# A new step order for the embedding and MLP pipeline, the table split moved to one engine, and a reordered load sequence

A Trainium2 kernel in raw Bass, reviewed for correctness before it was run.

## The reference

~~~python
import numpy as np
import jax
import jax.numpy as jnp
def _softmax(x, axis=-1):
    return jax.nn.softmax(x, axis=axis)
def _gelu(x):
    return jax.nn.gelu(x, approximate=True)
def _silu(x):
    return jax.nn.silu(x)
def _sigmoid(x):
    return jax.nn.sigmoid(x)
def _layernorm(x, axis=-1, eps=1e-05):
    m = jnp.mean(x, axis=axis, keepdims=True)
    v = jnp.var(x, axis=axis, keepdims=True)
    return (x - m) / jnp.sqrt(v + eps)
def _scatter_add(tgt, idx, src, axis=0):
    return tgt.at[idx].add(src)
def _segment_sum(src, seg, n):
    return jax.ops.segment_sum(src, seg, n)
kernel_name = 'mk_dlrm_tower_d1_rec_r8_ea8353'
def setup_inputs(seed: int=0):
    np.random.seed(seed)
    _w = jnp.asarray
    def _rec_inputs():
        import jax
        import jax.numpy as jnp
        _tk = jax.random.key(seed)
        ids = jnp.stack([jax.random.randint(jax.random.fold_in(_tk, 200 + f), (2048,), 0, v, jnp.int32) for f, v in enumerate([1000, 1250, 1250, 1250, 1250, 1000, 1250, 1000, 1250, 125000, 12500, 1000, 1250, 1000, 1000, 1000, 12500, 1250, 1000, 12500, 1250, 12500, 1250, 1000, 12500, 1000])], axis=1)
        tbl_0 = 0.05 * jax.random.normal(jax.random.fold_in(_tk, 500 + 0), (1000, 128), jnp.float32)
        tbl_1 = 0.05 * jax.random.normal(jax.random.fold_in(_tk, 500 + 1), (1250, 128), jnp.float32)
        tbl_2 = 0.05 * jax.random.normal(jax.random.fold_in(_tk, 500 + 2), (1250, 128), jnp.float32)
        tbl_3 = 0.05 * jax.random.normal(jax.random.fold_in(_tk, 500 + 3), (1250, 128), jnp.float32)
        tbl_4 = 0.05 * jax.random.normal(jax.random.fold_in(_tk, 500 + 4), (1250, 128), jnp.float32)
        tbl_5 = 0.05 * jax.random.normal(jax.random.fold_in(_tk, 500 + 5), (1000, 128), jnp.float32)
        tbl_6 = 0.05 * jax.random.normal(jax.random.fold_in(_tk, 500 + 6), (1250, 128), jnp.float32)
        tbl_7 = 0.05 * jax.random.normal(jax.random.fold_in(_tk, 500 + 7), (1000, 128), jnp.float32)
        tbl_8 = 0.05 * jax.random.normal(jax.random.fold_in(_tk, 500 + 8), (1250, 128), jnp.float32)
        tbl_9 = 0.05 * jax.random.normal(jax.random.fold_in(_tk, 500 + 9), (125000, 128), jnp.float32)
        tbl_10 = 0.05 * jax.random.normal(jax.random.fold_in(_tk, 500 + 10), (12500, 128), jnp.float32)
        tbl_11 = 0.05 * jax.random.normal(jax.random.fold_in(_tk, 500 + 11), (1000, 128), jnp.float32)
        tbl_12 = 0.05 * jax.random.normal(jax.random.fold_in(_tk, 500 + 12), (1250, 128), jnp.float32)
        tbl_13 = 0.05 * jax.random.normal(jax.random.fold_in(_tk, 500 + 13), (1000, 128), jnp.float32)
        tbl_14 = 0.05 * jax.random.normal(jax.random.fold_in(_tk, 500 + 14), (1000, 128), jnp.float32)
        tbl_15 = 0.05 * jax.random.normal(jax.random.fold_in(_tk, 500 + 15), (1000, 128), jnp.float32)
        tbl_16 = 0.05 * jax.random.normal(jax.random.fold_in(_tk, 500 + 16), (12500, 128), jnp.float32)
        tbl_17 = 0.05 * jax.random.normal(jax.random.fold_in(_tk, 500 + 17), (1250, 128), jnp.float32)
        tbl_18 = 0.05 * jax.random.normal(jax.random.fold_in(_tk, 500 + 18), (1000, 128), jnp.float32)
        tbl_19 = 0.05 * jax.random.normal(jax.random.fold_in(_tk, 500 + 19), (12500, 128), jnp.float32)
        tbl_20 = 0.05 * jax.random.normal(jax.random.fold_in(_tk, 500 + 20), (1250, 128), jnp.float32)
        tbl_21 = 0.05 * jax.random.normal(jax.random.fold_in(_tk, 500 + 21), (12500, 128), jnp.float32)
        tbl_22 = 0.05 * jax.random.normal(jax.random.fold_in(_tk, 500 + 22), (1250, 128), jnp.float32)
        tbl_23 = 0.05 * jax.random.normal(jax.random.fold_in(_tk, 500 + 23), (1000, 128), jnp.float32)
        tbl_24 = 0.05 * jax.random.normal(jax.random.fold_in(_tk, 500 + 24), (12500, 128), jnp.float32)
        tbl_25 = 0.05 * jax.random.normal(jax.random.fold_in(_tk, 500 + 25), (1000, 128), jnp.float32)
        _rk = jax.random.fold_in(_tk, 7)
        r_bottom_output = -0.000520686 + 1.00062 * jax.random.normal(jax.random.fold_in(_rk, 101), (2048, 128), jnp.float32)
        W_top1 = 0.0456912 * jax.random.normal(jax.random.fold_in(_tk, 801), (479, 512), jnp.float32)
        W_top2 = 0.0441942 * jax.random.normal(jax.random.fold_in(_tk, 802), (512, 256), jnp.float32)
        W_top3 = 0.0625 * jax.random.normal(jax.random.fold_in(_tk, 803), (256, 1), jnp.float32)
        b_top1 = jnp.zeros((512,), jnp.float32)
        b_top2 = jnp.zeros((256,), jnp.float32)
        return (r_bottom_output, ids, tbl_0, tbl_1, tbl_2, tbl_3, tbl_4, tbl_5, tbl_6, tbl_7, tbl_8, tbl_9, tbl_10, tbl_11, tbl_12, tbl_13, tbl_14, tbl_15, tbl_16, tbl_17, tbl_18, tbl_19, tbl_20, tbl_21, tbl_22, tbl_23, tbl_24, tbl_25, W_top1, b_top1, W_top2, b_top2, W_top3)
    r_bottom_output, ids, tbl_0, tbl_1, tbl_2, tbl_3, tbl_4, tbl_5, tbl_6, tbl_7, tbl_8, tbl_9, tbl_10, tbl_11, tbl_12, tbl_13, tbl_14, tbl_15, tbl_16, tbl_17, tbl_18, tbl_19, tbl_20, tbl_21, tbl_22, tbl_23, tbl_24, tbl_25, W_top1, b_top1, W_top2, b_top2, W_top3 = _rec_inputs()
    def _L0_rec_setup():
        import jax, jax.numpy as jnp
        import numpy as np
        NUM_FEATURES = 27
        _TRIU_I, _TRIU_J = np.triu_indices(NUM_FEATURES, k=1)
        key = jax.random.key(seed)
        k1, k2 = jax.random.split(key)
        bottom_output = jax.random.normal(k1, (2048, 128), dtype=jnp.float32)
        embeddings = jax.random.normal(k2, (2048, 26, 128), dtype=jnp.float32)
        return {'bottom_output': bottom_output, 'embeddings': embeddings}
    _L0_rec_all = _L0_rec_setup()
    _L0_rec_in = {k: v for k, v in _L0_rec_all.items() if k in ()}
    del _L0_rec_all
    return {'r_bottom_output': r_bottom_output, 'ids': ids, 'tbl_0': tbl_0, 'tbl_1': tbl_1, 'tbl_2': tbl_2, 'tbl_3': tbl_3, 'tbl_4': tbl_4, 'tbl_5': tbl_5, 'tbl_6': tbl_6, 'tbl_7': tbl_7, 'tbl_8': tbl_8, 'tbl_9': tbl_9, 'tbl_10': tbl_10, 'tbl_11': tbl_11, 'tbl_12': tbl_12, 'tbl_13': tbl_13, 'tbl_14': tbl_14, 'tbl_15': tbl_15, 'tbl_16': tbl_16, 'tbl_17': tbl_17, 'tbl_18': tbl_18, 'tbl_19': tbl_19, 'tbl_20': tbl_20, 'tbl_21': tbl_21, 'tbl_22': tbl_22, 'tbl_23': tbl_23, 'tbl_24': tbl_24, 'tbl_25': tbl_25, 'W_top1': W_top1, 'b_top1': b_top1, 'W_top2': W_top2, 'b_top2': b_top2, 'W_top3': W_top3}
def reference(r_bottom_output, ids, tbl_0, tbl_1, tbl_2, tbl_3, tbl_4, tbl_5, tbl_6, tbl_7, tbl_8, tbl_9, tbl_10, tbl_11, tbl_12, tbl_13, tbl_14, tbl_15, tbl_16, tbl_17, tbl_18, tbl_19, tbl_20, tbl_21, tbl_22, tbl_23, tbl_24, tbl_25, W_top1, b_top1, W_top2, b_top2, W_top3):
    import jax
    import jax.numpy as jnp
    def _L0_rec_ref(bottom_output, embeddings):
        import jax, jax.numpy as jnp
        import numpy as np
        NUM_FEATURES = 27
        _TRIU_I, _TRIU_J = np.triu_indices(NUM_FEATURES, k=1)
        all_emb = jnp.concatenate([bottom_output[:, None, :], embeddings], axis=1)
        gram = jnp.einsum('bfd,bgd->bfg', all_emb, all_emb)
        return gram[:, _TRIU_I, _TRIU_J]
    e = jnp.stack([tbl_0[ids[:, 0]], tbl_1[ids[:, 1]], tbl_2[ids[:, 2]], tbl_3[ids[:, 3]], tbl_4[ids[:, 4]], tbl_5[ids[:, 5]], tbl_6[ids[:, 6]], tbl_7[ids[:, 7]], tbl_8[ids[:, 8]], tbl_9[ids[:, 9]], tbl_10[ids[:, 10]], tbl_11[ids[:, 11]], tbl_12[ids[:, 12]], tbl_13[ids[:, 13]], tbl_14[ids[:, 14]], tbl_15[ids[:, 15]], tbl_16[ids[:, 16]], tbl_17[ids[:, 17]], tbl_18[ids[:, 18]], tbl_19[ids[:, 19]], tbl_20[ids[:, 20]], tbl_21[ids[:, 21]], tbl_22[ids[:, 22]], tbl_23[ids[:, 23]], tbl_24[ids[:, 24]], tbl_25[ids[:, 25]]], axis=1)
    z = _L0_rec_ref(r_bottom_output, e)
    z = z.reshape(z.shape[0], -1)
    h = jnp.concatenate([z, r_bottom_output], axis=1)
    h = jnp.maximum(h @ W_top1 + b_top1, 0.0)
    h = jnp.maximum(h @ W_top2 + b_top2, 0.0)
    y = h @ W_top3
    return y
_drawn_inputs = setup_inputs
def setup_inputs(seed=0):
    import zlib
    import numpy as np
    out = dict(_drawn_inputs(seed))
    spreads = {'b_top1': (0.0, 0.1), 'b_top2': (0.0, 0.1)}
    factors = {}
    for name, (base, spread) in spreads.items():
        noise = np.random.default_rng([zlib.crc32(name.encode()), seed]).standard_normal(out[name].shape)
        drawn = base * np.exp(spread * noise) if base else spread * noise
        out[name] = jnp.asarray(drawn.astype(out[name].dtype))
    for name, factor in factors.items():
        out[name] = (out[name] * factor).astype(out[name].dtype)
    return out
~~~

## The kernel before

This version passed the check below.

~~~python
from contextlib import ExitStack
import numpy as np
import concourse.bass as bass
from concourse import mybir
F32 = mybir.dt.float32
F16 = mybir.dt.float16
BF16 = mybir.dt.bfloat16
I32 = mybir.dt.int32
ALU = mybir.AluOpType
ACT = mybir.ActivationFunctionType
P = 128
BATCH = 2048
D = 128
NTAB = 26
NF = NTAB + 1
FP = 32
TILES = BATCH // P
TB = 2
BLOCKS = TILES // TB
NB = TB * P
S = 4
Q = P // S
QB = TB * Q
UQ = 8
UNITS = Q // UQ
K = (NF - 1) // 2
FC = 9
PC = FC * K
NC = NF // FC
GW = NF + K
H1, H2 = 512, 256
V = 1000
VP = 125
VC = V // VP
SPLIT = 3
ONEHOT = [0, 5, 7, 11, 13]
X = len(ONEHOT)
GATHERED = [f for f in range(NTAB) if f not in ONEHOT]
NG = len(GATHERED)
ORDER = [0] + [f + 1 for f in GATHERED] + [f + 1 for f in ONEHOT]
def cut(total, sizes):
    out, at = [], 0
    for n in sizes:
        out.append(range(at, at + n))
        at += n
    assert at == total
    return out
ROWS = cut(NG + 1, [4] * (NG // 4) + [NG + 1 - 4 * (NG // 4)])
PICKS = [range(NG + 1 + r.start, NG + 1 + r.stop) for r in cut(X, [2, 2, X - 4])]
NR = len(ROWS)
STEPS = [("gram", 1, 0), ("rows", 0, 0), ("gram", 1, 1), ("rows", 0, 1), ("pick", 0, 0), ("rows", 0, 2),
         ("pick", 0, 1), ("rows", 0, 3), ("pick", 0, 2), ("pick", 1, 0), ("rows", 0, 4), ("pick", 1, 1), ("rows", 0, 5),
         ("gram", 0, 0), ("rows", 1, 0), ("gram", 0, 1), ("rows", 1, 1), ("dense", 1), ("rows", 1, 2),
         ("rows", 1, 3), ("dense", 2), ("rows", 1, 4), ("dense", 3), ("pick", 1, 2), ("rows", 1, 5)]
GROUP_AT = {step: n for n, step in enumerate(s for s in STEPS if s[0] in ("pick", "rows"))}
GROUPS = len(GROUP_AT)
assert GROUPS % 2 == 0
ROWS_END = [GROUP_AT["rows", t, NR - 1] + 1 for t in range(TB)]
PICKS_END = [max(GROUP_AT["pick", t, g] for g in range(len(PICKS))) + 1 for t in range(TB)]
TILE_START = [min(n for s, n in GROUP_AT.items() if s[1] == t) for t in range(TB)]
TILE_END = [max(n for s, n in GROUP_AT.items() if s[1] == t) + 1 for t in range(TB)]
MLP = 7
def pair_rows():
    rows = []
    for f in range(NF):
        for k in range(1, K + 1):
            a, b = sorted((ORDER[f], ORDER[(f + k) % NF]))
            rows.append(a * NF - a * (a + 1) // 2 + b - a - 1)
    return rows
def wait(eng, sem, value):
    if isinstance(value, int) and value <= 0:
        return
    eng.wait_ge(sem, value)
def tower(nc, bottom, idx_rows, idx_cols, tables, w1p, w1b, b1, w2, b2, w3, consts, out):
    with ExitStack() as ctx:
        def sb(name, shape, dt=F32):
            return ctx.enter_context(nc.sbuf_tensor(name, shape, dt))
        def sem(name):
            return ctx.enter_context(nc.semaphore(name))
        const = sb("const", [P, P + VC])
        ident = const[:, 0:P]
        w1p_sb = sb("w1p_sb", [PC, NC, H1])
        w1b_sb = sb("w1b_sb", [P, H1])
        w2_sb = sb("w2_sb", [P, H1 // P, H2])
        w3_sb = sb("w3_sb", [P, H2 // P])
        b1_sb = sb("b1_sb", [P, H1 // P])
        b2_sb = sb("b2_sb", [P, H2 // P])
        parts = sb("parts", [VP, X, SPLIT, VC, D], BF16)
        raw = [sb(f"raw{n}", [VP, VC, D]) for n in range(2)]
        idx = [sb(f"idx{t}", [P, NG], I32) for t in range(TB)]
        rows = [sb(f"rows{t}", [P, NG + 1, D]) for t in range(TB)]
        ids32 = [sb(f"ids32_{t}", [P, X * P], I32) for t in range(TB)]
        ids16 = [sb(f"ids16_{t}", [P, X * P], F16) for t in range(TB)]
        onehot = [sb(f"onehot{t}", [VP, VC, X * P], BF16) for t in range(TB)]
        feat = [sb(f"feat{t}", [P, Q, S, FP]) for t in range(TB)]
        gram = sb("gram", [P, NF, QB])
        pairs = sb("pairs", [PC, NC, S, QB])
        botT = sb("botT", [P, S, TB, Q])
        h1 = sb("h1", [P, H1 // P, NB])
        h2 = sb("h2", [P, H2 // P, NB])
        y = sb("y", [1, BLOCKS, NB])
        scratch = nc.dram_tensor("scratch", (BLOCKS, P, GW, QB), F32, kind="Internal").ap()
        turn_ps = ctx.enter_context(nc.psum_tensor("turn_ps", [P, 2, 4, P], F32))
        gram_ps = ctx.enter_context(nc.psum_tensor("gram_ps", [P, 2, UQ, P], F32))
        mlp_ps = ctx.enter_context(nc.psum_tensor("mlp_ps", [P, 2, 2, NB], F32))
        const_in = sem("const_in")
        weights_in = sem("weights_in")
        raw_in = [sem(f"raw_in{n}") for n in range(2)]
        part_hi = sem("part_hi")
        rest_hi = sem("rest_hi")
        part_mid = sem("part_mid")
        part_lo = sem("part_lo")
        pad_zero = sem("pad_zero")
        idx_in = [sem(f"idx_in{t}") for t in range(TB)]
        bottom_in = [sem(f"bottom_in{t}") for t in range(TB)]
        ids_in = [sem(f"ids_in{t}") for t in range(TB)]
        gathered = [[sem(f"gathered{t}_{k}") for k in range(len(ROWS))] for t in range(TB)]
        tile_open = sem("tile_open")
        group_done = sem("group_done")
        group_out = sem("group_out")
        ids_fp16 = sem("ids_fp16")
        onehot_done = sem("onehot_done")
        unit_done = sem("unit_done")
        unit_out = sem("unit_out")
        gram_stored = sem("gram_stored")
        pairs_in = [sem(f"pairs_in{c}") for c in range(NC)]
        bot_done = sem("bot_done")
        mlp_done = sem("mlp_done")
        mlp_out = sem("mlp_out")
        y_stored = sem("y_stored")
        block = ctx.enter_context(nc.Block())
        @block.sync
        def _(sp):
            def load_ids(b, t):
                T = TB * b + t
                wait(sp, ids_fp16, T - 1)
                sp.dma_start(ids32[t][:, :], idx_cols[T].to_broadcast((P, X * P))).then_inc(ids_in[t], 16)
            def load_tile(b, t):
                T = TB * b + t
                wait(sp, group_done, GROUPS * (b - 1) + ROWS_END[t])
                sp.dma_start(idx[t][:, :], idx_rows[T]).then_inc(idx_in[t], 16)
                sp.dma_start(rows[t][:, 0, :], bottom[T]).then_inc(bottom_in[t], 16)
            def store_gram(b):
                sp.wait_ge(unit_out, TB * UNITS * (b + 1))
                sp.dma_start(scratch[b, :, 0:NF, :], gram[:, :, :]).then_inc(gram_stored, 16)
                sp.dma_start(scratch[b, :, NF:GW, :], gram[:, 0:K, :]).then_inc(gram_stored, 16)
            def load_pairs(b):
                sp.wait_ge(gram_stored, 2 * 16 * (b + 1))
                sp.wait_ge(bot_done, b + 1)
                for c in range(NC):
                    for s in range(S):
                        flat = scratch[b, s * FP:(s + 1) * FP, :, :].rearrange("f g q -> (f g) q")
                        at = FC * c * (GW + 1) + 1
                        src = flat[at:at + FC * (GW + 1), :].rearrange("(f g) n -> f g n", g=GW + 1)[:, 0:K, :]
                        sp.dma_start(pairs[:, c, s, :], src).then_inc(pairs_in[c], 16)
            def store_y(first, end):
                sp.wait_ge(mlp_out, MLP * end)
                sp.dma_start(out[:, first:end, :], y[:, first:end, :]).then_inc(y_stored, 16)
            def load_raw(x):
                wait(sp, part_lo, x - 1)
                sp.dma_start(raw[x % 2][:, :, :], tables[ONEHOT[x]].rearrange("(c p) d -> p c d", p=VP))\
                    .then_inc(raw_in[x % 2], 16)
            load_tile(0, 0)
            load_raw(0)
            load_ids(0, 0)
            sp.dma_start(const[:, :], consts).then_inc(const_in, 16)
            load_raw(1)
            load_tile(0, 1)
            load_ids(0, 1)
            for dst, src in ((w1p_sb, w1p), (w1b_sb, w1b), (w2_sb, w2), (w3_sb, w3), (b1_sb, b1), (b2_sb, b2)):
                sp.dma_start(dst[:], src).then_inc(weights_in, 16)
            for x in range(2, X):
                load_raw(x)
            load_ids(1, 0)
            load_tile(1, 0)
            with sp.Fori(1, BLOCKS - 1) as i:
                load_tile(i, 1)
                store_gram(i - 1)
                load_ids(i, 1)
                load_ids(i + 1, 0)
                load_pairs(i - 1)
                load_tile(i + 1, 0)
            load_tile(BLOCKS - 1, 1)
            store_gram(BLOCKS - 2)
            load_ids(BLOCKS - 1, 1)
            load_pairs(BLOCKS - 2)
            store_gram(BLOCKS - 1)
            load_pairs(BLOCKS - 1)
            store_y(0, BLOCKS - 1)
            store_y(BLOCKS - 1, BLOCKS)
            sp.wait_ge(y_stored, 16 * 2)
        @block.gpsimd
        def _(pool):
            def gather_tile(b, t):
                pool.wait_ge(idx_in[t], 16 * (b + 1))
                wait(pool, group_done, GROUPS * (b - 1) + ROWS_END[t])
                pool.sem_inc(tile_open, 1)
                for k, group in enumerate(ROWS):
                    for j in group:
                        if j == 0:
                            continue
                        pool.indirect_dma_start(
                            rows[t][:, j, :], None, tables[GATHERED[j - 1]],
                            bass.IndirectOffsetOnAxis(ap=idx[t][:, j - 1:j], axis=0)).then_inc(gathered[t][k], 16)
            for t in range(TB):
                gather_tile(0, t)
            with pool.Fori(1, BLOCKS) as i:
                for t in range(TB):
                    gather_tile(i, t)
        @block.tensor
        def _(pe):
            def group_slot(b, n):
                wait(pe, group_out, GROUPS * b + n - 1)
            def turn_rows(b, t, k):
                n = GROUP_AT["rows", t, k]
                group_slot(b, n)
                if k == 0:
                    pe.wait_ge(bottom_in[t], 16 * (b + 1))
                loads = len([j for j in ROWS[k] if j])
                pe.wait_ge(gathered[t][k], 16 * loads * (b + 1))
                for a, j in enumerate(ROWS[k]):
                    last = pe.transpose(turn_ps[:, n % 2, a, :], rows[t][:, j, :], ident)
                last.then_inc(group_done, 1)
            def pick_rows(b, t, g):
                n = GROUP_AT["pick", t, g]
                group_slot(b, n)
                pe.wait_ge(onehot_done, TB * b + t + 1)
                for a, j in enumerate(PICKS[g]):
                    x = j - NG - 1
                    if isinstance(b, int) and t == 0:
                        pe.wait_ge(part_lo, x + 1)
                    for c in range(VC):
                        for m in range(SPLIT):
                            last = pe.matmul(turn_ps[:, n % 2, a, :], parts[:, x, m, c, :],
                                             onehot[t][:, c, x * P:(x + 1) * P],
                                             start=(c == 0 and m == 0), stop=(c == VC - 1 and m == SPLIT - 1))
                last.then_inc(group_done, 1)
            def gram_unit(b, t, u):
                T = TB * b + t
                if u == 0:
                    pe.wait_ge(group_out, GROUPS * b + TILE_END[t])
                wait(pe, unit_out, UNITS * T + u - 1)
                for r in range(UQ):
                    q = u * UQ + r
                    last = pe.matmul(gram_ps[:, u % 2, r, 0:S * NF], feat[t][:, q, :, :],
                                     feat[t][:, q, :, 0:NF], start=(r % 4 == 0), stop=True,
                                     skip_group_check=True)
                last.then_inc(unit_done, 1)
            def dense(b, layer):
                if layer == 1:
                    pe.wait_ge(bot_done, b + 1)
                    if isinstance(b, int) and b == 0:
                        pe.wait_ge(weights_in, 16 * 6)
                    for j in range(4):
                        pe.matmul(mlp_ps[:, j // 2, j % 2, :], w1b_sb[:, j * P:(j + 1) * P],
                                  botT[:, :, :, :].rearrange("d s t q -> d (s t q)"),
                                  start=(j % 2 == 0), stop=False, skip_group_check=True)
                    for c in range(NC):
                        pe.wait_ge(pairs_in[c], 16 * S * (b + 1))
                        for j in range(4):
                            last = pe.matmul(mlp_ps[:, j // 2, j % 2, :], w1p_sb[:, c, j * P:(j + 1) * P],
                                             pairs[:, c, :, :].rearrange("p s q -> p (s q)"),
                                             start=False, stop=(c == NC - 1), skip_group_check=True)
                            if c == NC - 1:
                                last.then_inc(mlp_done, 1)
                elif layer == 2:
                    for j in range(2):
                        for c in range(4):
                            if j == 0:
                                pe.wait_ge(mlp_out, MLP * b + max(2, c + 1))
                            last = pe.matmul(mlp_ps[:, j, 0, :], w2_sb[:, c, j * P:(j + 1) * P], h1[:, c, :],
                                             start=(c == 0), stop=(c == 3))
                        last.then_inc(mlp_done, 1)
                else:
                    for c in range(2):
                        pe.wait_ge(mlp_out, MLP * b + 5 + c)
                        last = pe.matmul(mlp_ps[0:1, 0, 0, :], w3_sb[:, c:c + 1], h2[:, c, :],
                                         start=(c == 0), stop=(c == 1))
                    last.then_inc(mlp_done, 1)
            def block_steps(b):
                for step in STEPS:
                    if step[0] == "pick":
                        pick_rows(b, *step[1:])
                    elif step[0] == "rows":
                        turn_rows(b, *step[1:])
                    elif step[0] == "gram" and step[1] == 0:
                        for u in (2 * step[2], 2 * step[2] + 1):
                            gram_unit(b, 0, u)
                    elif isinstance(b, int) and b == 0:
                        continue
                    elif step[0] == "gram":
                        for u in (2 * step[2], 2 * step[2] + 1):
                            gram_unit(b - 1, 1, u)
                    else:
                        dense(b - 1, step[1])
            pe.wait_ge(const_in, 16)
            pe.wait_ge(pad_zero, TB)
            block_steps(0)
            with pe.Fori(1, BLOCKS) as i:
                block_steps(i)
            for u in range(UNITS):
                gram_unit(BLOCKS - 1, 1, u)
            for layer in (1, 2, 3):
                dense(BLOCKS - 1, layer)
        @block.scalar
        def _(act):
            def group_copy(b, kind, t, k):
                n = GROUP_AT[kind, t, k]
                group = ROWS[k] if kind == "rows" else PICKS[k]
                act.wait_ge(group_done, GROUPS * b + n + 1)
                if n == TILE_START[t]:
                    wait(act, unit_done, UNITS * (TB * (b - 1) + t + 1))
                    wait(act, bot_done, b)
                act.activation(feat[t][:, :, :, group.start:group.stop].rearrange("d q s f -> d f s q"),
                               turn_ps[:, n % 2, 0:len(group), :].rearrange("d f (s q) -> d f s q", s=S),
                               ACT.Copy).then_inc(group_out, 1)
            def bottom_copy(b):
                act.wait_ge(group_out, GROUPS * (b + 1))
                for t in range(TB):
                    last = act.activation(botT[:, :, t, :], feat[t][:, :, :, 0].rearrange("d q s -> d s q"), ACT.Copy)
                last.then_inc(bot_done, 1)
            def dense_copy(b, layer):
                for j in {1: range(4), 2: range(4, 6), 3: range(6, 7)}[layer]:
                    act.wait_ge(mlp_done, MLP * b + (j // 2 * 2 + 2 if layer == 1 else j + 1))
                    if layer == 1:
                        last = act.activation(h1[:, j, :], mlp_ps[:, j // 2, j % 2, :], ACT.Relu,
                                              bias=b1_sb[:, j:j + 1])
                    elif layer == 2:
                        last = act.activation(h2[:, j - 4, :], mlp_ps[:, j - 4, 0, :], ACT.Relu,
                                              bias=b2_sb[:, j - 4:j - 3])
                    else:
                        last = act.activation(y[0:1, b, :].rearrange("p (t s q) -> p s t q", s=S, t=TB),
                                              mlp_ps[0:1, 0, 0, :].rearrange("p (s t q) -> p s t q", s=S, t=TB),
                                              ACT.Copy)
                    last.then_inc(mlp_out, 1)
            def block_steps(b):
                for step in STEPS:
                    if step[0] in ("pick", "rows"):
                        group_copy(b, *step)
                    elif step[0] == "dense" and not (isinstance(b, int) and b == 0):
                        dense_copy(b - 1, step[1])
                bottom_copy(b)
            for x in range(X):
                act.wait_ge(raw_in[x % 2], 16 * (x // 2 + 1))
                act.activation(parts[:, x, 0, :, :], raw[x % 2][:, :, :], ACT.Copy).then_inc(part_hi, 1)
                act.wait_ge(rest_hi, x + 1)
                act.activation(parts[:, x, 1, :, :], raw[x % 2][:, :, :], ACT.Copy).then_inc(part_mid, 1)
            act.wait_ge(weights_in, 16 * 6)
            block_steps(0)
            with act.Fori(1, BLOCKS) as i:
                block_steps(i)
            for layer in (1, 2, 3):
                dense_copy(BLOCKS - 1, layer)
        @block.vector
        def _(dve):
            def onehots(b, t):
                dve.wait_ge(ids_in[t], 16 * (b + 1))
                dve.tensor_copy(ids16[t][:, :], ids32[t][:, :]).then_inc(ids_fp16, 1)
                dve.wait_ge(ids_fp16, TB * b + t + 1)
                wait(dve, group_done, GROUPS * (b - 1) + PICKS_END[t])
                for c in range(VC):
                    last = dve.tensor_scalar(onehot[t][:, c, :], ids16[t][0:VP, :], const[0:VP, P + c:P + c + 1],
                                             None, ALU.is_equal)
                last.then_inc(onehot_done, 1)
            def gram_copy(T, t):
                if t == 0:
                    wait(dve, gram_stored, 16 * T)
                for u in range(UNITS):
                    dve.wait_ge(unit_done, UNITS * T + u + 1)
                    at = t * Q + u * UQ
                    for s in range(S):
                        last = dve.tensor_copy(
                            gram[s * FP:(s + 1) * FP, :, at:at + UQ].rearrange("p g q -> p q g"),
                            gram_ps[s * FP:(s + 1) * FP, u % 2, :, s * NF:(s + 1) * NF])
                    last.then_inc(unit_out, 1)
            for t in range(TB):
                dve.memset(feat[t][:, :, :, NF:FP], 0.0).then_inc(pad_zero, 1)
            dve.wait_ge(const_in, 16)
            onehots(0, 0)
            for x in range(X):
                dve.wait_ge(part_hi, x + 1)
                dve.tensor_tensor(raw[x % 2][:, :, :], raw[x % 2][:, :, :], parts[:, x, 0, :, :],
                                  ALU.subtract).then_inc(rest_hi, 1)
                dve.wait_ge(part_mid, x + 1)
                dve.wait_ge(rest_hi, x + 1)
                dve.tensor_tensor(parts[:, x, 2, :, :], raw[x % 2][:, :, :], parts[:, x, 1, :, :],
                                  ALU.subtract).then_inc(part_lo, 1)
            onehots(0, 1)
            gram_copy(0, 0)
            with dve.Fori(1, BLOCKS) as i:
                onehots(i, 0)
                gram_copy(2 * i - 1, 1)
                onehots(i, 1)
                gram_copy(2 * i, 0)
            gram_copy(TILES - 1, 1)
def kernel(**inputs):
    import concourse.bacc as bacc
    from concourse.bass_utils import run_bass_kernel_spmd
    nc = bacc.Bacc("TRN2", target_bir_lowering=False, num_devices=1)
    arrays = {}
    def given(name, a):
        a = np.ascontiguousarray(a)
        arrays[name] = a
        return nc.dram_tensor(name, a.shape, mybir.dt.from_np(a.dtype), kind="ExternalInput").ap()
    ids = np.asarray(inputs["ids"])
    w1 = np.asarray(inputs["W_top1"])
    npairs = NF * K
    bottom = given("bottom", np.asarray(inputs["r_bottom_output"]).reshape(TILES, P, D))
    idx_rows = given("idx_rows", ids[:, GATHERED].reshape(TILES, P, NG))
    idx_cols = given("idx_cols", ids[:, ONEHOT].reshape(TILES, P, X).transpose(0, 2, 1).reshape(TILES, 1, X * P))
    tables = [given(f"tbl_{f}", inputs[f"tbl_{f}"]) for f in range(NTAB)]
    w1p = given("w1p", w1[pair_rows()].reshape(NC, PC, H1).transpose(1, 0, 2))
    w1b = given("w1b", w1[npairs:])
    b1 = given("b1", np.asarray(inputs["b_top1"]).reshape(H1 // P, P).T)
    w2 = given("w2", np.asarray(inputs["W_top2"]).reshape(H1 // P, P, H2).transpose(1, 0, 2))
    b2 = given("b2", np.asarray(inputs["b_top2"]).reshape(H2 // P, P).T)
    w3 = given("w3", np.asarray(inputs["W_top3"]).reshape(H2 // P, P).T)
    consts = np.zeros((P, P + VC), np.float32)
    consts[:, 0:P] = np.eye(P)
    consts[:, P:] = np.arange(P)[:, None] + VP * np.arange(VC)[None, :]
    consts = given("consts", consts)
    out = nc.dram_tensor("out", (1, BLOCKS, NB), F32, kind="ExternalOutput").ap()
    tower(nc, bottom, idx_rows, idx_cols, tables, w1p, w1b, b1, w2, b2, w3, consts, out)
    r = run_bass_kernel_spmd(nc, [arrays], core_ids=[0])
    return r.results[0]["out"].reshape(BATCH, 1)
~~~

## The change

The change re-interleaves the PE and ScalarE steps so that each block opens with a one-hot pick, spreads the other picks between the row transposes, and ends with the last MLP layer. The hi/mid/lo bf16 split of the five small tables now runs wholly on VectorE, chained by one `split` semaphore, which leaves ScalarE free at the start. The sync queue loads ids, constants and raw tables before the weights, and loads the second tile's ids at the top of each trip so that the one-hots are ready earlier.

~~~diff
--- before.py
+++ after.py
@@ -47,12 +47,12 @@
     return out
 ROWS = cut(NG + 1, [4] * (NG // 4) + [NG + 1 - 4 * (NG // 4)])
 PICKS = [range(NG + 1 + r.start, NG + 1 + r.stop) for r in cut(X, [2, 2, X - 4])]
 NR = len(ROWS)
-STEPS = [("gram", 1, 0), ("rows", 0, 0), ("gram", 1, 1), ("rows", 0, 1), ("pick", 0, 0), ("rows", 0, 2),
-         ("pick", 0, 1), ("rows", 0, 3), ("pick", 0, 2), ("pick", 1, 0), ("rows", 0, 4), ("pick", 1, 1), ("rows", 0, 5),
-         ("gram", 0, 0), ("rows", 1, 0), ("gram", 0, 1), ("rows", 1, 1), ("dense", 1), ("rows", 1, 2),
-         ("rows", 1, 3), ("dense", 2), ("rows", 1, 4), ("dense", 3), ("pick", 1, 2), ("rows", 1, 5)]
+STEPS = [("pick", 0, 0), ("gram", 1, 0), ("rows", 0, 0), ("gram", 1, 1), ("rows", 0, 1), ("pick", 0, 1),
+         ("rows", 0, 2), ("pick", 0, 2), ("rows", 0, 3), ("pick", 1, 0), ("rows", 0, 4), ("rows", 0, 5),
+         ("pick", 1, 1), ("gram", 0, 0), ("rows", 1, 0), ("gram", 0, 1), ("rows", 1, 1), ("dense", 1),
+         ("rows", 1, 2), ("pick", 1, 2), ("rows", 1, 3), ("dense", 2), ("rows", 1, 4), ("rows", 1, 5), ("dense", 3)]
 GROUP_AT = {step: n for n, step in enumerate(s for s in STEPS if s[0] in ("pick", "rows"))}
 GROUPS = len(GROUP_AT)
 assert GROUPS % 2 == 0
 ROWS_END = [GROUP_AT["rows", t, NR - 1] + 1 for t in range(TB)]
@@ -105,11 +105,9 @@
         mlp_ps = ctx.enter_context(nc.psum_tensor("mlp_ps", [P, 2, 2, NB], F32))
         const_in = sem("const_in")
         weights_in = sem("weights_in")
         raw_in = [sem(f"raw_in{n}") for n in range(2)]
-        part_hi = sem("part_hi")
-        rest_hi = sem("rest_hi")
-        part_mid = sem("part_mid")
+        split = sem("split")
         part_lo = sem("part_lo")
         pad_zero = sem("pad_zero")
         idx_in = [sem(f"idx_in{t}") for t in range(TB)]
         bottom_in = [sem(f"bottom_in{t}") for t in range(TB)]
@@ -160,30 +158,30 @@
                 wait(sp, part_lo, x - 1)
                 sp.dma_start(raw[x % 2][:, :, :], tables[ONEHOT[x]].rearrange("(c p) d -> p c d", p=VP))\
                     .then_inc(raw_in[x % 2], 16)
             load_tile(0, 0)
-            load_raw(0)
             load_ids(0, 0)
             sp.dma_start(const[:, :], consts).then_inc(const_in, 16)
+            load_raw(0)
             load_raw(1)
             load_tile(0, 1)
             load_ids(0, 1)
+            for x in range(2, X):
+                load_raw(x)
             for dst, src in ((w1p_sb, w1p), (w1b_sb, w1b), (w2_sb, w2), (w3_sb, w3), (b1_sb, b1), (b2_sb, b2)):
                 sp.dma_start(dst[:], src).then_inc(weights_in, 16)
-            for x in range(2, X):
-                load_raw(x)
             load_ids(1, 0)
             load_tile(1, 0)
             with sp.Fori(1, BLOCKS - 1) as i:
+                load_ids(i, 1)
                 load_tile(i, 1)
                 store_gram(i - 1)
-                load_ids(i, 1)
                 load_ids(i + 1, 0)
                 load_pairs(i - 1)
                 load_tile(i + 1, 0)
+            load_ids(BLOCKS - 1, 1)
             load_tile(BLOCKS - 1, 1)
             store_gram(BLOCKS - 2)
-            load_ids(BLOCKS - 1, 1)
             load_pairs(BLOCKS - 2)
             store_gram(BLOCKS - 1)
             load_pairs(BLOCKS - 1)
             store_y(0, BLOCKS - 1)
@@ -339,13 +337,8 @@
                         group_copy(b, *step)
                     elif step[0] == "dense" and not (isinstance(b, int) and b == 0):
                         dense_copy(b - 1, step[1])
                 bottom_copy(b)
-            for x in range(X):
-                act.wait_ge(raw_in[x % 2], 16 * (x // 2 + 1))
-                act.activation(parts[:, x, 0, :, :], raw[x % 2][:, :, :], ACT.Copy).then_inc(part_hi, 1)
-                act.wait_ge(rest_hi, x + 1)
-                act.activation(parts[:, x, 1, :, :], raw[x % 2][:, :, :], ACT.Copy).then_inc(part_mid, 1)
             act.wait_ge(weights_in, 16 * 6)
             block_steps(0)
             with act.Fori(1, BLOCKS) as i:
                 block_steps(i)
@@ -377,15 +370,19 @@
                 dve.memset(feat[t][:, :, :, NF:FP], 0.0).then_inc(pad_zero, 1)
             dve.wait_ge(const_in, 16)
             onehots(0, 0)
             for x in range(X):
-                dve.wait_ge(part_hi, x + 1)
-                dve.tensor_tensor(raw[x % 2][:, :, :], raw[x % 2][:, :, :], parts[:, x, 0, :, :],
-                                  ALU.subtract).then_inc(rest_hi, 1)
-                dve.wait_ge(part_mid, x + 1)
-                dve.wait_ge(rest_hi, x + 1)
-                dve.tensor_tensor(parts[:, x, 2, :, :], raw[x % 2][:, :, :], parts[:, x, 1, :, :],
-                                  ALU.subtract).then_inc(part_lo, 1)
+                whole = raw[x % 2]
+                dve.wait_ge(raw_in[x % 2], 16 * (x // 2 + 1))
+                dve.tensor_copy(parts[:, x, 0, :, :], whole[:, :, :]).then_inc(split, 1)
+                dve.wait_ge(split, 3 * x + 1)
+                dve.tensor_tensor(whole[:, :, :], whole[:, :, :], parts[:, x, 0, :, :], ALU.subtract)\
+                   .then_inc(split, 1)
+                dve.wait_ge(split, 3 * x + 2)
+                dve.tensor_copy(parts[:, x, 1, :, :], whole[:, :, :]).then_inc(split, 1)
+                dve.wait_ge(split, 3 * x + 3)
+                dve.tensor_tensor(parts[:, x, 2, :, :], whole[:, :, :], parts[:, x, 1, :, :], ALU.subtract)\
+                   .then_inc(part_lo, 1)
             onehots(0, 1)
             gram_copy(0, 0)
             with dve.Fori(1, BLOCKS) as i:
                 onehots(i, 0)
~~~

## The check

The check is the build for the chip, then a run in the instruction-level simulator with its race detector on. The run must end, and the outputs must be finite and agree with the reference within bounds. The ways it can end:

A. it passes
B. a data race: two accesses to the same memory (SBUF, PSUM or DRAM) that nothing orders, a PSUM bank conflict among them
C. a semaphore race: a wait that different increments can meet, or an increment or clear that is not ordered with a wait and can change what the wait sees
D. deadlock or hang: instructions wait on each other for ever, whether the build finds the cycle, the simulator stops, or the run times out
E. NaN or inf turns up in an output or on the way
F. wrong values: finite, but they differ from the reference by more than the check allows
G. a read of memory that was never written or still holds another tile's data, or an access out of bounds
H. the build refuses the kernel: no space, an operand or instruction that the hardware rules do not allow, or a check of the builder such as low-precision accumulation
I. the chip stops the program with an error

## The review, before the run

**Derived counts.** The new `STEPS` gives 18 groups, still even, so `n % 2` keeps its parity across blocks. Tile 0 owns n = 0,1,2,3,4,5,6,8,9 and tile 1 owns n = 7 and 10 to 17. `ROWS_END` = [10, 18], `PICKS_END` = [6, 15], `TILE_START` = [0, 7], `TILE_END` = [10, 18]. Every step still occurs exactly once.

**turn_ps.** Each half is one bank. `wait(pe, group_out, GROUPS * b + n - 1)` guarantees that group n-2 was copied. For the new opening pick this is 18b-1, which covers n = 16 of the previous block. Safe.

**feat.** Pick (0,0) is now the first writer of `feat[0]`, and `n == TILE_START[t]` holds for it. ScalarE therefore waits for `unit_done` 4(2b-1) and `bot_done` b. Tile 1 waits for 8b at n = 7. Gram (0,·) waits for `group_out` 18b+10, and no tile 0 group has n above 9. Gram (1,·) of block b-1 waits for 18b. Safe.

**Split chain.** Per x, `split` rises to 3x+1, 3x+2 and 3x+3. Each following DVE instruction waits for exactly that value, so every same-engine read-after-write and the in-place overwrite of `whole` are ordered. `part_lo` sits on the last subtraction, and in-order DVE completion covers the two earlier parts. PE waits `part_lo >= x + 1` for all five x in tile 0's picks, which precede every tile 1 pick. `load_raw(x)` waits for `part_lo` x-1, so a raw buffer is reloaded only after its last read. `raw_in` targets are 16, 32 and 48 on buffer 0.

**Prologue deadlock.** Weights now follow `load_raw(4)`, which needs `part_lo` 3. DVE reaches that with `const_in`, `ids_in[0]` and the raw loads only. All of these are issued earlier, and DVE no longer waits on ScalarE. ScalarE then passes `weights_in` 96, and `load_tile(1, 0)` needs `group_done` 10, which comes after it. PE has no direct weights wait in block 1 because b is an expression there. It is still ordered, since ScalarE's first `group_out` follows its weights wait.

**Steady-state deadlock.** In trip i, `load_ids(i, 1)` waits for `ids_fp16` 2i, the conversion in `onehots(i-1, 1)`. That depends only on the start of PE block i-1. `load_tile(i, 1)` then needs `group_done` 18i. Block i-1 uses pairs i-2, loaded in the previous trip. Pick (0,0) needs `onehots(i, 0)`; its ids came in the previous trip, and DVE does it before `gram_copy(2i-1, 1)`, so the pick ahead of gram (1,·) closes no cycle. Pick (1,0) needs ids loaded at the top of trip i. The last trip is peeled in the same order.

**mlp_ps, the place that deserves the least trust.** Dense 3 is now last in the block, and the next dense 1 rewrites bank 0 with only a `bot_done` wait in front. `dense_copy(b-1, 3)` runs on ScalarE in block b before `bottom_copy(b)`, whose increment makes `bot_done` b+1. Dense(b,1) waits for that value, so the read is finished. In dense 3, `mlp_out` 7b+5 frees bank 0, and ScalarE's remaining read is in bank 1. Across engines, dense 3 waits for layer 2 copies that ScalarE does before rows (1,4). Its own copy waits for `mlp_done` 7b+7, already issued before the next pick. No cycle.

**pairs and botT.** `load_pairs(i-1)` follows `bot_done` i, hence all groups of block i-1. Those finish after dense(i-2,1), because rows (1,2) follows it on PE. `bottom_copy` follows `dense_copy` layer 1, so `botT` was already read.

**onehot, rows, ids, gram.** `onehot[t]` is rewritten after `group_done` 18(b-1)+6 or +15, both past the last pick. Row reloads wait for 10 or 18. `ids32[1]` is reloaded only after its conversion. Gram stores and copies keep their order.

**Numerics, shapes, build.** DVE casts fp32 to bf16 in place of ScalarE, and each remainder is still subtracted from the stored part, so three parts recover the value. All operands of the split start at partition 0. SBUF and PSUM sizes are unchanged, fewer semaphores exist, and no removed name is still used.

A 94%, B 2%, C 0.5%, D 1.5%, E 0.3%, F 0.7%, G 0.3%, H 0.5%, I 0.2%.

Forecast: A

## The result

The version passed the check.

## Which parts matter

Each of these was run through the same check:

- the change without its part at lines 51 to 54 (from `STEPS = [("gram", 1, 0), ("rows", 0, 0), ("gram", 1, 1), ("rows", 0, 1`) of the kernel before: passed the check

## Why

The run passed, so the orderings below held in the simulator. Which line carries each one is read from the code.

**The opening pick.** On PE, `pick_rows(b, 0, 0)` now precedes `gram_unit(b - 1, 1, u)`. It waits for `onehot_done` 2b+1. On VectorE, `onehots(i, 0)` precedes `gram_copy(2 * i - 1, 1)`, so the pick's one-hots never wait for the later gram units. With those two VectorE lines exchanged, VectorE would wait in `gram_copy` for `unit_done`. PE would sit at the pick, ahead of the gram units that raise it, waiting for `onehots`. That is a deadlock (not run).

**The prologue.** The weights are now issued after `load_raw(4)`, which waits for `part_lo` 3. ScalarE starts with `act.wait_ge(weights_in, 16 * 6)`, so nothing VectorE needs to reach `part_lo` 3 may come from ScalarE. The split is now wholly on VectorE. It needs `const_in`, `ids_in[0]` and `raw_in`; the ids and constants are issued before any load that waits for `part_lo`. If the constants were issued after `load_raw(2)`, the sync queue would wait for `part_lo` 1 while VectorE, ahead of its split, waited for `const_in` (not run).

**The split chain.** Each of the three later instructions waits for 3x+1, 3x+2 or 3x+3 of `split`, the value the previous one produces. The Trainium skill, page "VectorE: DVE Perf Modes", says program order alone does not make a same-engine read after a write safe, so these waits are needed. Without `dve.wait_ge(split, 3 * x + 1)`, the first subtraction would read `parts[:, x, 0, :, :]` with nothing ordering it after the copy (not run). `part_lo` sits on the instruction that has waited for 3x+3, so PE's wait for x+1 covers all three parts. The reload of `raw` waits for `part_lo` x-1, after the last reader of that buffer.

**`mlp_ps` at the block end.** Dense 3 now ends the step list. Before, later group copies followed its ScalarE copy, so in the tail `gram_unit`'s wait for `group_out` 18·7+18 = 144 also lay behind that copy. Now the copy follows the last group copy and 144 no longer covers it. What remains is `pe.wait_ge(bot_done, b + 1)`: `bottom_copy(b)` comes after `dense_copy(b - 1, 3)` in ScalarE's order. If `bottom_copy` were called before the step loop's last dense copy, `dense(BLOCKS - 1, 1)` could write bank 0 while ScalarE still read it (not run).

**Derived counts.** There are 18 groups, so `n % 2` alternates across blocks and `wait(pe, group_out, GROUPS * b + n - 1)` still guards each `turn_ps` bank. `ROWS_END`, `PICKS_END`, `TILE_START` and `TILE_END` are computed from `STEPS`, giving [10, 18], [6, 15], [0, 7] and [10, 18]. The old list gave [11, 18], [7, 17], [0, 7] and [11, 18], so constants left from it would have made some waits later here and none earlier; another reorder need not be so lucky.

**Numerics.** Each remainder is taken from the value actually stored in `parts`, so the next part picks up the previous rounding. The outputs agreed within bounds.

**What the runs settle.** With the old `STEPS` and the rest of the change, the kernel also passed. So the new split and load order do not depend on the new step order. The new `STEPS` with the old split and load order was not run, and no failing neighbour is shown. Speed is not settled either.

## On a chip

The tail's reuse of `mlp_ps` bank 0 rests on ScalarE finishing `dense_copy(b - 1, 3)` before `bottom_copy` raises `bot_done`; the Trainium skill, page "PSUM — Partial Sum Buffer", calls ScalarE's queue strict FIFO, but no chip run is shown. By the page "SBUF — State Buffer", VectorE copies in a 2-port mode can hold up descriptor generation for DMAs issued from GpSimd, so the moved split could delay the first gathers, which costs time and not correctness.

## The review in hindsight

The forecast was right. Two steps decided it: "DVE does it before `gram_copy(2i-1, 1)`, so the pick ahead of gram (1,·) closes no cycle", and the prologue trace that ends in "DVE no longer waits on ScalarE". It also chose the right place to distrust, `mlp_ps`, and closed it with `bot_done`.

Two points could be firmer, and neither changes the verdict. For the split it wrote that "in-order DVE completion covers the two earlier parts". The firmer reason is in the code: the instruction that raises `part_lo` has itself waited for `split` 3x+3, and the earlier waits chain back to the first copy.

On `mlp_ps` it saw that only `bot_done` is left in front, but did not name the second guard that the move removed. In the tail the wait for `group_out` 144 used to lie behind the dense 3 copy and now does not, so `bot_done` alone orders the read and the next write.

## What to carry to other kernels

When steps of a software pipeline are reordered, list for each moved step the waits that used to cover it by position, and check which are still behind it, the peeled last block included. When a wait moves ahead of other work on one engine, check that the engine which satisfies it does that work in a compatible order. When a chain moves onto VectorE alone, check that each read after a write is behind a wait that covers that write, or an explicit drain, because the Trainium skill says that program order there is not enough, and check the in-place overwrites as well.
